# A change to a kernel

A Trainium2 kernel in raw Bass. Each change is traced through the code before it is run; then its result is given, and at the end why.

## The inputs

The reference program's inputs, by name, type and shape:

~~~text
x: float32 [16, 128, 128]
ctx_1024: float32 [16, 77, 128]
g_xattn: float32 [1]
g_ffn: float32 [1]
L0_xattn_Wq: float32 [128, 128]
L0_xattn_Wk: float32 [128, 128]
L0_xattn_Wv: float32 [128, 128]
L0_xattn_gru_wih: float32 [384, 128]
L0_xattn_gru_whh: float32 [384, 128]
L0_xattn_gru_bih: float32 [384]
L0_xattn_gru_bhh: float32 [384]
L0_xattn_slot_norm_w: float32 [128]
L0_xattn_input_norm_w: float32 [128]
L0_ffn_Wg: float32 [128, 8]
L0_ffn_W_in: float32 [8, 128, 512]
L0_ffn_W_out: float32 [8, 256, 128]
~~~

## The kernel

This version passes the check below. Parts that the changes do not touch are left out, as marked.

~~~python
from contextlib import ExitStack
import concourse.bass as bass
from concourse import mybir
F32 = mybir.dt.float32
F32R = mybir.dt.float32r
BF16 = mybir.dt.bfloat16
I32 = mybir.dt.int32
ALU = mybir.AluOpType
ACT = mybir.ActivationFunctionType
AX = mybir.AxisListType
P = 128
D = 128
K = 128
NUM_ITERS = 3
# ... lines 15 to 18 left out
GB = 4
GN = GB * K
TOPK = 2
def flamingo_block(nc, x, ctx_in, g_xattn, g_ffn, Wq, Wk, Wv, wih, whh, bih, bhh, slot_w, input_w, Wg, W_in, W_out,
                   out):
    B, _, _ = x.shape
    M = ctx_in.shape[1]
    E = Wg.shape[1]
    F = W_out.shape[1]
    G = B // GB
    NS = G * NUM_ITERS
    CAP = -(-TOPK * B * K * 5 // (4 * E))
    CH = CAP // P
    WIN = 2 * CAP
# ... lines 33 to 43 left out
    with ExitStack() as st:
        def sb(name, shape, dt=F32):
            return st.enter_context(nc.sbuf_tensor(name, shape, dt))
# ... lines 47 to 49 left out
        windows = nc.dram_tensor("windows", [E * WIN, ROW], F32, kind="Internal").ap()
# ... lines 51 to 71 left out
        cols = sb("cols", [P, 8])
        hcols = sb("hcols", [P, 6])
        rzb = sb("rzb", [P, 2])
# ... lines 75 to 111 left out
        hnb = sb("hnb", [P, GN])
# ... lines 113 to 118 left out
        rows_sb = sb("rows_sb", [P, B, ROW])
        mv1 = sb("mv1", [P, B, 2])
        ve1 = sb("ve1", [P, G, GB])
        rs1 = sb("rs1", [P, B])
        centre = sb("centre", [P, P])
        xw = sb("xw", [P, 2, B, E])
        logit = sb("logit", [P, GB, E])
        srt = sb("srt", [P, GB, E])
        who = sb("who", [P, GB, E], mybir.dt.uint32)
        oh = sb("oh", [P, 2, GB, TOPK, E], BF16)
        osum = sb("osum", [P, TOPK * E])
        before = sb("before", [P, G + 1, TOPK * E], BF16)
        earg = sb("earg", [P, GB, E])
        ex = sb("ex", [P, GB, E])
# ... lines 133 to 141 stand in the diff
        dest_f = sb("dest_f", [P, GB, TOPK])
        dest = sb("dest", [P, B, TOPK], I32)
        cnt = sb("cnt", [P, E])
        start_f = sb("start_f", [P, E])
        start = sb("start", [P, E], I32)
        win = sb("win", [P, 2, CH, ROW])
        winT = sb("winT", [P, 2, CAP])
        act_a = sb("act_a", [P, 2, NA * P])
        hid = sb("hid", [P, 2, FC, CAP])
        y = sb("y", [P, 2, CH, D])
        m_eq = sb("m_eq", [P, CH, E])
        m_t = sb("m_t", [P, CH])
        m_i = sb("m_i", [P, CH])
        m_d = sb("m_d", [P, CH])
# ... lines 156 to 161 left out
        idx = sb("idx", [P, 2, CH], I32)
        bank = [st.enter_context(nc.psum_tensor(f"bank{i}", [P, 512], F32)) for i in range(8)]
        score_ps, turn_ps = bank[0], bank[1]
        hr_ps, hz_ps, hn_ps, xn_ps = bank[4:8]
# ... lines 166 to 171 left out
        names = ("ld_rows ld_wqk ld_wv ld_whh ld_wih ld_wg ld_g consts ident_ok pre_mm pre_act pre_dve cols_ok "
                 "csq_ok csum_ok cms_ok rstdc_ok st0_ok mv0_ok ve0_ok rs0_ok sq0_ok sqe_ok rstd_ready slots0_ok "
                 "hcols_ok biases_ok tg_ok vones_ok "
                 "upd_done upd_out updT_done updT_out state_turned stats_sum sms_ready scores_done scores_out "
                 "scoresT_done nmaxraw_ok nmax_ready exp_done zinv_ok probs_ready asum_ok ainv_ok hn_done hn_out "
                 "r_gate z_gate n_gate r_done z_done rhn_ok narg_ready cand_ready diff_ok gdiff_ok state_ready "
                 "x1_ready st1_ok mv1_ok ve1_ok rs1_ok rows_ready lg_done logit_ok centre_ok wgc_ok std0_ok xw_ok nmr_ok ft earg_ok ex_ok "
                 "oh_ok before_ok rank_out rank_done dest_ok cnt_done start_ok zeroed prefilled scattered "
                 "win_read0 win_read1 winT_done winT_out unit_done gelu_done hid_done outA_done outB_done "
                 "moe idx_ok gate_ok y_ready shared0 shared1 sum_ok out_ready stored ld_win0 ld_win1 ld_wout0 ld_wout1 gate_step w_hi_ok upd_lo_ok hi_ok split_ok").split()
        S = {n: sem(n) for n in names}
# ... lines 183 to 198 left out
        def later(e, first=2):
            return not isinstance(e, int) or e >= first
        def load_shares(eng, g):
            for k, dst in enumerate((slots0, x_tok)):
                r0 = k * T + g * GN
                eng.dma_start(dst[:, g * GB:(g + 1) * GB, :], shares[r0:r0 + GN, :].rearrange("(b p) d -> p b d", p=P))\
# ... lines 205 to 210 left out
        def _(sp):
# ... lines 212 to 233 left out
            for e in range(E):
                dst = windows[e * WIN + CAP:(e + 1) * WIN, :].rearrange("(p c) r -> p (c r)", c=CH)
                sp.dma_start(dst, zeros[:]).then_inc(S["zeroed"], 16)
# ... lines 237 to 241 left out
            def read_window(e, h):
                first = sp.value_load(start[0:1, e:e + 1] if isinstance(e, int) else start[0:1, bass.ds(e, 1)],
# ... lines 244 to 274 left out
        def _(pool):
# ... lines 276 to 281 left out
            pool.tensor_scalar(centre[:], ident[:], -1.0 / D, None, ALU.add).then_inc(S["centre_ok"], 1)
# ... lines 283 to 294 left out
            def power(dst, src, n, done):
                pool.tensor_tensor(dst, src, neg_half[0:dst.shape[0], 0:n], ALU.pow).then_inc(done, 1)
# ... lines 297 to 302 left out
            def rstd_ctx(g):
                c = slice(g * GB, (g + 1) * GB)
                pool.wait_ge(S["csum_ok"], g + 1)
                pool.tensor_scalar(cms[:, c], csum[:, c], 1.0 / D, RMS_EPS, ALU.mult, ALU.add)\
                    .then_inc(S["cms_ok"], 1)
                pool.wait_ge(S["cms_ok"], g + 1)
                power(rstd_c[:, c], cms[:, c], GB, S["rstdc_ok"])
            def split_state(g, before):
                state, hi, lo = (t[:, g * GB:(g + 1) * GB, :].rearrange("p b k -> p (b k)")
                                 for t in (slotsT, state_hi, state_lo))
                pool.tensor_tensor(hi, state, zeros[:, 0:GN], ALU.add).then_inc(S["hi_ok"], 1)
# ... lines 314 to 331 left out
            for g in range(1, G):
                split_first(g)
            def state_diff(s, g):
                pool.wait_ge(S["cand_ready"], s + 1)
                pool.tensor_tensor(diff[:], state_of(g), cand[:], ALU.subtract).then_inc(S["diff_ok"], 1)
            def step(s, g):
                state_diff(s - 1, (g - 1) % G)
                c = slice((g - 2) % G * GB, (g - 2) % G * GB + GB)
                pool.wait_ge(S["sms_ready"], s - 1)
                power(rstd[:, c], sms[:], GB, S["rstd_ready"])
                pool.wait_ge(S["state_ready"], s - 1)
                split_state((g - 2) % G, s + (G - 2))
            state_diff(0, 0)
            with pool.Fori(2, NS - 2, G) as s0:
# ... lines 346 to 365 stand in the diff
                    pool.wait_ge(S["y_ready"], 2 * e + half + 1)
                    for c in range(c0, c1):
                        pool.indirect_dma_start(shares, bass.IndirectOffsetOnAxis(idx[:, e % 2, c:c + 1], 0),
                                                y[:, e % 2, c, :], None, bounds_check=TOPK * T - 1,
                                                oob_is_err=False).then_inc(S[f"shared{e % 2}"], 16)
        @block.scalar
        def _(act):
            def load_x(g):
                act.dma_start(x_tok[:, g * GB:(g + 1) * GB, :],
                              x[g * GB:(g + 1) * GB].rearrange("b p d -> p b d")).then_inc(ld_x[g], 16)
            load_x(0)
            for i, v in enumerate((bih, bhh)):
                act.dma_start(prow[3 * i:3 * i + 3, :], v.rearrange("(c p) -> c p", p=D)).then_inc(S["ld_rows"], 16)
            for g in range(1, G):
# ... lines 380 to 388 left out
            def take(i):
                what, part, bk, who = jobs[i]
                act.wait_ge(S["pre_mm"], i + 1)
                if what == "ctxT":
                    b0, n = CT0[part], NCT[part]
                    src, dst = bank[bk][:, 0:n * M], ctxT[:, b0:b0 + n, :].rearrange("p b m -> p (b m)")
                elif what == "slots0T":
                    src = bank[bk][:]
                    dst = slotsT[:, part * GB:(part + 1) * GB, :].rearrange("p b k -> p (b k)")
                else:
                    src, hi = bank[bk][:, 0:3 * D], {"whhT": whh_hi, "wihT": wih_hi}[what]
                    nc.scalar.activation(hi[:].rearrange("p c d -> p (c d)"), src, ACT.Copy)\
                        .then_inc(S["w_hi_ok"], 1)
                    return
                nc.scalar.activation(dst, src, ACT.Copy).then_inc(S["pre_act"], 1)
            context_squares(0)
            for i in (0, 2, 4, 5):
                take(i)
            context_squares(1)
            for i in (8, 9):
                take(i)
            def exps(s, g):
                par = g % 2
                act.wait_ge(S["nmax_ready"], s + 1)
                if not isinstance(s, int) or s >= 2:
                    act.wait_ge(S["upd_done"], s - 1)
                for j in range(GB):
                    b = g * GB + j
                    last = nc.scalar.activation(probs[:, par, j, :], turn_ps[0:M, j * K:(j + 1) * K], ACT.Exp,
                                                bias=nmax[:, j:j + 1], scale=rstd_c[:, b:b + 1],
                                                accum_out=zsum[:, j:j + 1])
                last.then_inc(S["exp_done"], 1)
# ... lines 421 to 424 left out
                    last = nc.scalar.activation(sjunk[:, j, :], turn_ps[:, j * D:(j + 1) * D], ACT.Square,
                                                accum_out=ssum[:, j:j + 1])
                last.then_inc(S["stats_sum"], 1)
            def candidate(s):
                act.wait_ge(S["narg_ready"], s + 1)
                if not isinstance(s, int) or s >= 1:
                    act.wait_ge(S["state_ready"], s)
                nc.scalar.activation(cand[:], narg[:], ACT.Tanh, bias=cols[:, 2:3]).then_inc(S["cand_ready"], 1)
            def step(s, g, with_stats=True, with_next=True, then=None):
                if with_stats:
                    stats(s)
                if not isinstance(s, int) or s >= 1:
                    candidate(s - 1)
                act.wait_ge(S["updT_done"], s + 1)
# ... lines 439 to 454 stand in the diff
                if not isinstance(s, int) or s >= 1:
                    act.wait_ge(S["gdiff_ok"], s)
                nc.scalar.activation(tz[:], hz_ps[:], ACT.Tanh, bias=rzb[:, 1:2], scale=0.5).then_inc(S["z_done"], 1)
            def rows(g):
                act.wait_ge(S["nmr_ok"], g + 1)
                for b in range(g * GB, (g + 1) * GB):
                    last = nc.scalar.activation(rows_sb[:, b, 0:D], x1[:, b, :], ACT.Identity,
                                                bias=nmr[:, b:b + 1], scale=rs1[:, b:b + 1])
                last.then_inc(S["rows_ready"], 1)
            def route_exp(g):
                act.wait_ge(S["earg_ok"], g + 1)
                act.wait_ge(S["rs1_ok"], g + 1)
                for j in range(GB):
                    last = nc.scalar.activation(ex[:, j, :], earg[:, j, :], ACT.Exp,
                                                scale=rs1[:, g * GB + j:g * GB + j + 1], accum_out=pz[:, j:j + 1])
                last.then_inc(S["ex_ok"], 1)
            exps(0, 0)
            take(10)
            context_squares(2)
            context_squares(3)
            take(13)
            take(17)
            act.wait_ge(S["biases_ok"], 1)
            act.wait_ge(S["ld_g"], 32)
            act.wait_ge(S["tg_ok"], 1)
            nc.scalar.activation(tg[:], gts[:], ACT.Tanh).then_inc(S["tg_ok"], 1)
            for s in range(2):
                step(s, s, with_stats=False)
            with act.Fori(2, NS - 2, G) as s0:
# ... lines 484 to 493 stand in the diff
            def turn_out(e, h):
                act.wait_ge(S["winT_done"], e + 1)
                if later(e):
                    act.wait_ge(S["unit_done"], (e - 1) * UNITS)
                nc.scalar.activation(winT[:, h, 0:4 * P], bank[4][:], ACT.Copy)
                nc.scalar.activation(winT[:, h, 4 * P:CAP], bank[5][:, 0:CAP - 4 * P], ACT.Copy)\
                    .then_inc(S["winT_out"], 1)
            def expert(e0, h, units0, last=False):
                for u in range(UNITS):
                    half = u // FC
                    n = (HALF[half][1] - HALF[half][0]) * P
                    q = units0 + (h * UNITS + u)
                    act.wait_ge(S["unit_done"], q + 1)
                    if later(q):
# ... lines 508 to 528 left out
        def _(pe):
# ... lines 530 to 576 left out
            def score(s, g):
                if not isinstance(s, int) or s >= 1:
                    pe.wait_ge(S["scores_out"], s)
                if not isinstance(s, int) or s >= G:
# ... lines 581 to 598 left out
            def update(s, g):
                pe.wait_ge(S["probs_ready"], s + 1)
                if not isinstance(s, int) or s >= 1:
# ... lines 602 to 620 left out
            def gate_hn(s, g):
                pe.wait_ge(S["split_ok"], s + 1)
                if not isinstance(s, int) or s >= 1:
                    pe.wait_ge(S["hn_out"], s)
                of_state(hn_ps, 2, g, True).then_inc(S["hn_done"], 1)
            def gates_h(s, g):
                if not isinstance(s, int) or s >= 1:
                    pe.wait_ge(S["r_done"], s)
                of_state(hr_ps, 0, g, False)
                if not isinstance(s, int) or s >= 1:
                    pe.wait_ge(S["z_done"], s)
                of_state(hz_ps, 1, g, False)
            def gates_x(s):
# ... lines 634 to 636 left out
                if not isinstance(s, int) or s >= 1:
                    pe.wait_ge(S["narg_ready"], s)
                of_update(xn_ps, 2, True).then_inc(S["n_gate"], 1)
            def logits(g):
                pe.wait_ge(S["state_ready"], NS - G + g + 1)
                pe.wait_ge(S["scores_out"], NS)
                if g:
                    pe.wait_ge(S["logit_ok"], g)
                    pe.wait_ge(S["rank_out"], 1)
                for j in range(GB):
                    last = nc.tensor.matmul(bank[0][:, 384 + j * E:384 + (j + 1) * E], slotsT[:, g * GB + j, :],
                                            score_w[:, 0, M:M + E], start=True, stop=True)
                last.then_inc(S["lg_done"], 1)
            def ranks(g):
                W = TOPK * E
                o = rank_ps(g)
                now = oh[:, g % 2].rearrange("p t k e -> p (t k e)")
                pe.wait_ge(S["before_ok"], g + 1)
                if g:
                    pe.wait_ge(S["rank_out"], g)
                pe.wait_ge(S["oh_ok"], g + 1)
                nc.tensor.matmul(o, ones_b[:], before[:, g, :].unsqueeze(1).to_broadcast([P, GB, W]),
                                 start=True, stop=False)
                for j in range(1, GB):
                    for k in range(j, GB):
                        nc.tensor.matmul(o[:, k * W:(k + 1) * W], ones_b[:], now[:, (j - 1) * W:j * W],
                                         start=False, stop=False, skip_group_check=True)
                nc.tensor.matmul(o, tri[:], now, start=False, stop=True).then_inc(S["rank_done"], 1)
# ... lines 665 to 677 left out
            def step(s, g, stats_before, more=True):
                if not isinstance(s, int) or s >= 2:
                    pe.wait_ge(S["exp_done"], s + 1)
                    turn_state(s - 2, (g - 2) % G)
                update(s, g)
                turn_scores(s + 1, stats_before)
                if more:
                    score(s + 2, (g + 2) % G)
                turn_update(s)
                gate_hn(s, g)
                gates_h(s, g)
                gates_x(s)
            for s in range(2):
                step(s, s, None)
            with pe.Fori(2, NS - 2, G) as s0:
                for k in range(G):
                    step(s0 + k, (k + 2) % G, (S["stats_sum"], s0 + (k - 1)))
            step(NS - 2, 2, (S["x1_ready"], 1), more=False)
            logits(0)
            ranks(0)
            s, g = NS - 1, 3
            pe.wait_ge(S["exp_done"], NS)
            turn_state(s - 2, 1)
# ... lines 701 to 710 stand in the diff
            ranks(2)
            pe.wait_ge(S["x1_ready"], 3)
            turn_state(NS - 1, 3)
            logits(3)
            ranks(3)
            pe.wait_ge(S["before_ok"], G + 1)
            nc.tensor.matmul(bank[7][:, 0:E], ones_b[:], before[:, G, 0:E], start=True, stop=True)\
                .then_inc(S["cnt_done"], 1)
            def turn_window(e, h, dmas):
                pe.wait_ge(S[f"win_read{h}"], dmas)
                if later(e, 1):
                    pe.wait_ge(S["winT_out"], e)
                for c in range(CH):
                    o = bank[4][:, c * P:(c + 1) * P] if c < 4 else bank[5][:, 0:P]
# ... lines 725 to 771 left out
        def _(dve):
# ... lines 773 to 775 left out
            nc.vector.memset(rows_sb[:, :, D + 1:ROW], 0.0).then_inc(S["vones_ok"], 1)
            nc.vector.memset(v_one[:, :, D:D + 1], 1.0).then_inc(S["vones_ok"], 1)
            def norm_x(g):
                dve.wait_ge(ld_x[g], 16)
                for b in range(g * GB, (g + 1) * GB):
                    last = nc.vector.bn_stats(st6[:, b, :], x_tok[:, b, :])
                last.then_inc(S["st0_ok"], 1)
                dve.wait_ge(S["st0_ok"], g + 1)
                for b in range(g * GB, (g + 1) * GB):
                    last = nc.vector.bn_aggr(mv0[:, b, :], st6[:, b, :])
                last.then_inc(S["mv0_ok"], 1)
                c = slice(g * GB, (g + 1) * GB)
                dve.wait_ge(S["mv0_ok"], g + 1)
                nc.vector.tensor_scalar(ve0[:, c], mv0[:, c, 1], LN_EPS, None, ALU.add).then_inc(S["ve0_ok"], 1)
                dve.wait_ge(S["ve0_ok"], g + 1)
                nc.vector.reciprocal(vi0[:, c], ve0[:, c]).then_inc(S["sq0_ok"], 1)
                dve.wait_ge(S["sq0_ok"], 2 * g + 1)
                nc.vector.tensor_tensor(vi0[:, c], vi0[:, c], mv0[:, c, 1], ALU.mult).then_inc(S["sq0_ok"], 1)
                dve.wait_ge(S["sq0_ok"], 2 * g + 2)
                nc.vector.tensor_scalar(sq0[:, c], vi0[:, c], RMS_EPS, None, ALU.add).then_inc(S["sqe_ok"], 1)
            def apply_x(g):
                dve.wait_ge(S["rs0_ok"], g + 1)
                for b in range(g * GB, (g + 1) * GB):
                    last = nc.vector.tensor_scalar(slots0[:, b, :], x_tok[:, b, :], mv0[:, b, 0:1], rs0[:, b:b + 1],
                                                   ALU.subtract, ALU.mult)
                last.then_inc(S["slots0_ok"], 1)
                c = slice(g * GB, (g + 1) * GB)
                nc.vector.tensor_tensor(std0[:, c], ve0[:, c], rs0[:, c], ALU.mult).then_inc(S["std0_ok"], 1)
            def take(i):
# ... lines 805 to 815 left out
                elif what == "params":
                    nc.vector.tensor_copy(cols[:], bank[bk][:, 0:8]).then_inc(S["cols_ok"], 1)
                    dve.wait_ge(S["cols_ok"], 1)
                    nc.vector.tensor_scalar(wvT[:], bank[bk][:, 128:256], cols[:, 7:8], None, ALU.mult)\
                        .then_inc(S["cols_ok"], 1)
                    nc.vector.tensor_scalar(mT[:], bank[bk][:, 256:384], cols[:, 7:8], SCALE, ALU.mult, ALU.mult)\
                        .then_inc(S["pre_dve"], 1)
                elif what == "score_w":
                    b0, n = CT0[part], NCT[part]
                    nc.vector.tensor_scalar(score_w[:, b0:b0 + n, 0:M],
                                            bank[bk][:, 0:n * M].rearrange("p (b m) -> p b m", m=M), cols[:, 6:7],
                                            None, ALU.mult).then_inc(S["pre_dve"], 1)
                else:
                    c = slice(part * GB, (part + 1) * GB)
                    dve.wait_ge(S["rstdc_ok"], part + 1)
                    nc.vector.tensor_tensor(v_one[:, c, 0:D], bank[bk][0:M, :].rearrange("p (b d) -> p b d", d=D),
                                            bc(rstd_c[:, c], D), ALU.mult).then_inc(S["pre_dve"], 1)
            def scale_scores(s, g, x_round=None):
                dve.wait_ge(S["scores_done"], s + 1)
                dve.wait_ge(S["rstd_ready"], s + 1)
                if not isinstance(s, int) or s >= 1:
                    dve.wait_ge(S["scoresT_done"], s)
                src = score_ps[:, 0:GB * (M + E)].rearrange("p (b m) -> p b m", m=M + E)
                if x_round is not None:
                    dve.wait_ge(S["std0_ok"], g + 1)
                    nc.vector.tensor_tensor(xw[:, x_round, g * GB:(g + 1) * GB, :], src[:, :, M:M + E],
                                            bc(std0[:, g * GB:(g + 1) * GB], E), ALU.mult).then_inc(S["xw_ok"], 1)
                nc.vector.tensor_tensor(scores[:], src[:, :, 0:M],
                                        bc(rstd[:, g * GB:(g + 1) * GB], M), ALU.mult).then_inc(S["scores_out"], 1)
            def neg_max(s, g):
                dve.wait_ge(S["scoresT_done"], s + 1)
                nc.vector.tensor_reduce(nmax_raw[:], turn_ps[0:M, :].rearrange("p (b k) -> p b k", k=K), AX.X,
                                        ALU.max, negate=True).then_inc(S["nmaxraw_ok"], 1)
                dve.wait_ge(S["nmaxraw_ok"], s + 1)
                if not isinstance(s, int) or s >= 1:
                    dve.wait_ge(S["exp_done"], s)
                nc.vector.tensor_tensor(nmax[:], nmax_raw[:], rstd_c[:, g * GB:(g + 1) * GB], ALU.mult)\
                    .then_inc(S["nmax_ready"], 1)
            def norm_probs(s, g):
                dve.wait_ge(S["exp_done"], s + 1)
                nc.vector.reciprocal(zinv[:], zsum[:]).then_inc(S["zinv_ok"], 1)
                dve.wait_ge(S["zinv_ok"], s + 1)
                nc.vector.tensor_tensor(probs[:, g % 2], probs[:, g % 2], bc(zinv[:], K), ALU.mult)\
                    .then_inc(S["probs_ready"], 1)
            def norm_update(s):
                dve.wait_ge(S["upd_done"], s + 1)
                for h in range(2):
                    src = bank[2 + h][:].rearrange("p (b w) -> p b w", w=256)[:, :, D]
                    last = nc.vector.tensor_scalar(asum[:, 2 * h:2 * h + 2], src, ATTN_EPS, None, ALU.add)
# ... lines 865 to 868 left out
                if not isinstance(s, int) or s >= 1:
                    dve.wait_ge(S["updT_done"], s)
                for h in range(2):
                    src = bank[2 + h][:].rearrange("p (b w) -> p b w", w=256)[:, :, 0:D]
                    last = nc.vector.tensor_tensor(upd[:, 2 * h:2 * h + 2, :], src, bc(ainv[:, 2 * h:2 * h + 2], D),
                                                   ALU.mult)
                last.then_inc(S["upd_out"], 1)
            def reset_gate(s):
                dve.wait_ge(S["r_done"], s + 1)
                dve.wait_ge(S["hn_out"], s + 1)
                nc.vector.scalar_tensor_tensor(rhn[:], tr[:], 1.0, hnb[:], ALU.add, ALU.mult)\
                    .then_inc(S["rhn_ok"], 1)
            def cand_arg(s):
                dve.wait_ge(S["n_gate"], s + 1)
                dve.wait_ge(S["rhn_ok"], s + 1)
                if not isinstance(s, int) or s >= 1:
                    dve.wait_ge(S["cand_ready"], s)
                nc.vector.tensor_tensor(narg[:], rhn[:], xn_ps[:], ALU.add).then_inc(S["narg_ready"], 1)
# ... lines 887 to 889 left out
            def new_state(s, g):
# ... lines 891 to 893 left out
                nc.vector.scalar_tensor_tensor(gdiff[:], tz[:], 1.0, diff[:], ALU.add, ALU.mult)\
                    .then_inc(S["gdiff_ok"], 1)
                dve.wait_ge(S["gdiff_ok"], s + 1)
                nc.vector.scalar_tensor_tensor(state, gdiff[:], 0.5, cand[:], ALU.mult, ALU.add)\
# ... lines 898 to 901 left out
            def mean_squares(s):
                dve.wait_ge(S["stats_sum"], s - 1)
                nc.vector.tensor_scalar(sms[:], ssum[:], 1.0 / D, RMS_EPS, ALU.mult, ALU.add)\
                    .then_inc(S["sms_ready"], 1)
            def step(s, g, x_round=None):
                scale_scores(s + 1, (g + 1) % G, x_round)
                if not isinstance(s, int) or s >= 1:
                    cand_arg(s - 1)
                norm_update(s)
                neg_max(s + 1, (g + 1) % G)
                low_update(s)
                if not isinstance(s, int) or s >= 1:
                    new_state(s - 1, (g - 1) % G)
                if not isinstance(s, int) or s >= 2:
                    mean_squares(s)
                norm_probs(s + 1, (g + 1) % G)
                reset_gate(s)
            n_ft = [0]
            def link(ins):
                n_ft[0] += 1
                ins.then_inc(S["ft"], 1)
                dve.wait_ge(S["ft"], n_ft[0])
            def residual(g):
                c = slice(g * GB, (g + 1) * GB)
                dve.wait_ge(S["state_turned"], NS - G + g + 1)
                dve.wait_ge(S["tg_ok"], 2)
                nc.vector.scalar_tensor_tensor(x1[:, c, :].rearrange("p b d -> p (b d)"), turn_ps[:], tg[:, 0:1],
                                               x_tok[:, c, :].rearrange("p b d -> p (b d)"), ALU.mult, ALU.add)\
                    .then_inc(S["x1_ready"], 1)
            def moments(g):
                c = slice(g * GB, (g + 1) * GB)
                dve.wait_ge(S["x1_ready"], g + 1)
                for b in range(g * GB, (g + 1) * GB):
                    last = nc.vector.bn_stats(st6[:, b, :], x1[:, b, :])
                link(last)
                for b in range(g * GB, (g + 1) * GB):
# ... lines 938 to 956 stand in the diff
                nc.vector.scalar_tensor_tensor(nmr[:, c], mv1[:, c, 0], -1.0, rs1[:, c], ALU.mult, ALU.mult)\
                    .then_inc(S["nmr_ok"], 1)
            def choose(g):
                q = g % 2
                dve.wait_ge(S["lg_done"], g + 1)
                dve.wait_ge(S["consts"], 8)
                dve.wait_ge(S["xw_ok"], g + 1)
                nc.vector.scalar_tensor_tensor(logit[:], bank[0][:, 384:384 + GB * E]
                                               .rearrange("p (t e) -> p t e", e=E), tg[:, 0:1],
                                               xw[:, 0, g * GB:(g + 1) * GB, :], ALU.mult, ALU.add)\
                    .then_inc(S["logit_ok"], 1)
                dve.wait_ge(S["logit_ok"], g + 1)
                for j in range(GB):
                    last = nc.vector.max(srt[:, j, :], logit[:, j, :])
                link(last)
                for j in range(GB):
                    last = nc.vector.max_index(who[:, j, :], srt[:, j, :], logit[:, j, :])
                link(last)
                nc.vector.tensor_tensor(oh[:, q], eid[:].unsqueeze(1).unsqueeze(1).to_broadcast([P, GB, TOPK, E]),
                                        bc(who[:, :, 0:TOPK], E), ALU.is_equal).then_inc(S["oh_ok"], 1)
                nc.vector.tensor_tensor(earg[:], srt[:], srt[:, :, 0:1].to_broadcast([P, GB, E]), ALU.subtract)\
                    .then_inc(S["earg_ok"], 1)
                nc.vector.tensor_scalar(brow[:], who[:, :, 0:TOPK], float(WIN), CAP - 1.0, ALU.mult, ALU.add)
                dve.wait_ge(S["oh_ok"], g + 1)
                link(nc.vector.tensor_reduce(osum[:], oh[:, q].rearrange("p t k e -> p (k e) t"), AX.X, ALU.add))
                nc.vector.tensor_tensor(before[:, g + 1, :], before[:, g, :], osum[:], ALU.add)\
                    .then_inc(S["before_ok"], 1)
                nc.vector.tensor_copy(rows_sb[:, g * GB:(g + 1) * GB, EX1], who[:, :, 1])
            def route(g):
                c = slice(g * GB, (g + 1) * GB)
                rk = rows_sb[:, c, RK:RK + TOPK]
                dve.wait_ge(S["rank_done"], g + 1)
                nc.vector.tensor_tensor(prod[:], oh[:, g % 2], rank_ps(g)
                                        .rearrange("p (t k e) -> p t k e", k=TOPK, e=E), ALU.mult)\
                    .then_inc(S["rank_out"], 1)
                dve.wait_ge(S["rank_out"], g + 1)
                link(nc.vector.tensor_reduce(rk, prod[:], AX.X, ALU.add))
                nc.vector.tensor_scalar(far[:], rk, float(CAP), FAR, ALU.is_ge, ALU.mult)
                nc.vector.tensor_tensor(dest_f[:, :, 0], brow[:, :, 0], rk[:, :, 0], ALU.subtract)
# ... lines 996 to 1029 stand in the diff
                later_round = dve.snap((s0 - 2) // G)
                for k in range(G):
                    step(s0 + k, (k + 2) % G, x_round=later_round if k == 0 else None)
            s, g = NS - 2, 2
            scale_scores(s + 1, 3)
            cand_arg(s - 1)
            residual(0)
            norm_update(s)
            neg_max(s + 1, 3)
            low_update(s)
# ... lines 1040 to 1076 stand in the diff
            nc.vector.tensor_tensor(start[:], first_row[:], start_f[:], ALU.subtract)\
                .then_inc(S["start_ok"], 1)
            def places(e, h, dma0, shared_before, links0):
                w = win[:, h]
                before = links0 + h * LINKS
                dve.wait_ge(S[f"win_read{h}"], dma0 + 16)
                nc.vector.tensor_tensor(m_eq[:], eid[:].unsqueeze(1).to_broadcast([P, CH, E]),
                                        bc(w[:, :, EX1], E), ALU.is_equal).then_inc(S["gate_step"], 1)
                nc.vector.tensor_scalar(m_b[:], w[:, :, EX1], e_now[:], None, ALU.not_equal)
                dve.wait_ge(S["gate_step"], before + 1)
                nc.vector.tensor_tensor(m_eq[:], m_eq[:], cnt[:].unsqueeze(1).to_broadcast([P, CH, E]),
                                        ALU.mult).then_inc(S["gate_step"], 1)
                nc.vector.tensor_scalar(m_z[:], w[:, :, TOK1], 0.0, FAR, ALU.is_equal, ALU.mult)
                dve.wait_ge(S["gate_step"], before + 2)
                nc.vector.tensor_reduce(m_n[:], m_eq[:], AX.X, ALU.add).then_inc(S["gate_step"], 1)
                nc.vector.tensor_scalar(m_t[:], w[:, :, TOK1], T - 1.0, None, ALU.add)
                nc.vector.scalar_tensor_tensor(m_p[:, :, 0], w[:, :, RK], float(CAP), w[:, :, PR], ALU.is_lt,
                                               ALU.mult)
                dve.wait_ge(S["gate_step"], before + 3)
                nc.vector.tensor_tensor(m_n[:], m_n[:], w[:, :, RK + 1], ALU.add).then_inc(S["gate_step"], 1)
                nc.vector.tensor_scalar(e_now[:], e_now[:], 1.0, None, ALU.add)
                dve.wait_ge(S["gate_step"], before + 4)
                nc.vector.scalar_tensor_tensor(m_p[:, :, 1], m_n[:], float(CAP), w[:, :, PR + 1], ALU.is_lt,
                                               ALU.mult).then_inc(S["gate_step"], 1)
                nc.vector.scalar_tensor_tensor(m_t[:], m_b[:], -float(T), m_t[:], ALU.mult, ALU.add)
                dve.wait_ge(S["gate_step"], before + 5)
                nc.vector.tensor_tensor(m_a[:], m_p[:, :, 0], m_p[:, :, 1], ALU.add)
# ... lines 1104 to 1108 left out
                nc.vector.tensor_tensor(idx[:, h, :], m_t[:], m_z[:], ALU.add).then_inc(S["idx_ok"], 1)
                nc.vector.tensor_scalar(m_a[:], m_a[:], 1e-9, None, ALU.max).then_inc(S["gate_step"], 1)
            def gates(h, links0):
# ... lines 1112 to 1114 left out
                nc.vector.tensor_tensor(m_d[:], m_d[:], m_b[:], ALU.mult).then_inc(S["gate_step"], 1)
                dve.wait_ge(S["gate_step"], before + 8)
                nc.vector.tensor_tensor(m_d[:], m_d[:], m_p[:, :, 1], ALU.add).then_inc(S["gate_step"], 1)
                dve.wait_ge(S["gate_step"], before + 9)
                nc.vector.scalar_tensor_tensor(m_g[:, h, :], m_d[:], tg[:, 1:2], m_i[:], ALU.mult, ALU.mult)\
                    .then_inc(S["gate_ok"], 1)
            def expert(e0, h, units0, dma0, shared0, links0):
                e = e0 + h
                places(e, h, dma0, shared0, links0)
                for u in range(UNITS):
# ... lines 1125 to 1129 left out
                    nc.vector.tensor_tensor(hid[:, h, f, c0:c1], act_a[:, u % 2, 0:c1 - c0],
                                            bank[2 * (u % 2) + 1][:, 0:c1 - c0], ALU.mult).then_inc(S["hid_done"], 1)
                    if u == 0:
                        gates(h, links0)
                for half, (c0, c1) in enumerate(HALF):
                    dve.wait_ge(S["outB_done" if half else "outA_done"], e + 1)
                    dve.wait_ge(S["gate_ok"], e + 1)
                    nc.vector.tensor_tensor(y[:, h, c0:c1, :],
                                            bank[6 + half][:, 0:(c1 - c0) * D].rearrange("p (c d) -> p c d", d=D),
                                            bc(m_g[:, h, c0:c1], D), ALU.mult).then_inc(S["y_ready"], 1)
# ... lines 1140 to 1149 left out
            for g in range(G):
                c = slice(g * GB, (g + 1) * GB)
                dve.wait_ge(ld_share[g], 32)
                nc.vector.tensor_tensor(slots0[:, c, :], slots0[:, c, :], x_tok[:, c, :], ALU.add)\
                    .then_inc(S["sum_ok"], 1)
                dve.wait_ge(S["sum_ok"], g + 1)
                nc.vector.tensor_tensor(x1[:, c, :], x1[:, c, :], slots0[:, c, :], ALU.add)\
# ... lines 1157 to 1176 left out
~~~

## The check

Each version is built for the chip and then run in the instruction-level simulator with its race detector on. The run must end, and the outputs must be finite and agree with the reference within bounds. A version can fail by a data race, a semaphore race, a deadlock, NaN or inf, wrong values, a read of memory that it has not written, or a refusal by the build. The simulator fills memory that was never written with NaN and refuses most reads of bytes that still belong to an earlier tile.

## Change 1, to the kernel above

~~~diff
--- before.py
+++ after.py
@@ -133,9 +133,6 @@
         pz = sb("pz", [P, GB])
         pinv = sb("pinv", [P, GB])
         nmr = sb("nmr", [P, B])
-        nw_i = sb("nw_i", [P, GB], I32)
-        nw_y = sb("nw_y", [P, GB])
-        nw_t = sb("nw_t", [P, GB])
         prod = sb("prod", [P, GB, TOPK, E])
         brow = sb("brow", [P, GB, TOPK])
         far = sb("far", [P, GB, TOPK])
@@ -346,20 +343,25 @@
                 for k in range(G):
                     step(s0 + k, (k + 2) % G)
             state_diff(NS - 3, 1)
-            for g in range(2):
+            def rstd_rows(g):
                 pool.wait_ge(S["ve1_ok"], g + 1)
                 power(rs1[:, g * GB:(g + 1) * GB], ve1[:, g, :], GB, S["rs1_ok"])
-            def place(g):
-                pool.wait_ge(S["dest_ok"], g + 1)
-                if g == 0:
-                    pool.wait_ge(S["zeroed"], 16 * E)
-                for b in range(g * GB, (g + 1) * GB):
+            def place(tiles):
+                for b in tiles:
+                    pool.wait_ge(S["dest_ok"], b // GB + 1)
                     for k in range(TOPK):
                         pool.indirect_dma_start(windows, bass.IndirectOffsetOnAxis(dest[:, b, k:k + 1], 0),
                                                 rows_sb[:, b, :], None, bounds_check=E * WIN - 1,
                                                 oob_is_err=False).then_inc(S["scattered"], 16)
-            for g in range(G):
-                place(g)
+            rstd_rows(0)
+            pool.wait_ge(S["zeroed"], 16 * E)
+            place(range(GB // 2))
+            rstd_rows(1)
+            place(range(GB // 2, GB))
+            for g in range(1, G):
+                if g + 1 < G:
+                    rstd_rows(g + 1)
+                place(range(g * GB, (g + 1) * GB))
             pool.wait_ge(S["prefilled"], 16 * TOPK * G)
             for e in range(E):
                 for half, (c0, c1) in enumerate(HALF):
@@ -439,16 +441,16 @@
                 if not isinstance(s, int) or s >= 1:
                     act.wait_ge(S["n_gate"], s)
                 nc.scalar.activation(upd_hi[:], bank[2][:], ACT.Copy).then_inc(S["updT_out"], 1)
+                if with_next:
+                    exps(s + 1, (g + 1) % G)
+                act.wait_ge(S["hn_done"], s + 1)
+                if not isinstance(s, int) or s >= 1:
+                    act.wait_ge(S["rhn_ok"], s)
+                nc.scalar.activation(hnb[:], hn_ps[:], ACT.Identity, bias=hcols[:, 5:6], scale=0.5)\
+                    .then_inc(S["hn_out"], 1)
                 if then is not None:
                     rows(then)
                     route_exp(then)
-                if with_next:
-                    exps(s + 1, (g + 1) % G)
-                act.wait_ge(S["hn_done"], s + 1)
-                if not isinstance(s, int) or s >= 1:
-                    act.wait_ge(S["rhn_ok"], s)
-                nc.scalar.activation(hnb[:], hn_ps[:], ACT.Identity, bias=hcols[:, 5:6], scale=0.5)\
-                    .then_inc(S["hn_out"], 1)
                 act.wait_ge(S["r_gate"], s + 1)
                 nc.scalar.activation(tr[:], hr_ps[:], ACT.Tanh, bias=rzb[:, 0:1], scale=0.5).then_inc(S["r_done"], 1)
                 act.wait_ge(S["z_gate"], s + 1)
@@ -484,10 +486,10 @@
                 for k in range(G):
                     step(s0 + k, (k + 2) % G)
             step(NS - 2, 2, with_stats=False)
-            step(NS - 1, 3, with_stats=False, with_next=False, then=0)
+            rows(0)
+            route_exp(0)
+            step(NS - 1, 3, with_stats=False, with_next=False, then=1)
             candidate(NS - 1)
-            rows(1)
-            route_exp(1)
             for g in range(2, G):
                 rows(g)
                 route_exp(g)
@@ -701,10 +703,10 @@
             update(s, g)
             gate_hn(s, g)
             turn_update(s)
+            logits(1)
             gates_h(s, g)
+            ranks(1)
             gates_x(s)
-            logits(1)
-            ranks(1)
             pe.wait_ge(S["x1_ready"], 2)
             turn_state(NS - 2, 2)
             logits(2)
@@ -938,19 +940,6 @@
                     last = nc.vector.bn_aggr(mv1[:, b, :], st6[:, b, :])
                 link(last)
                 nc.vector.tensor_scalar(ve1[:, g, :], mv1[:, c, 1], LN_EPS, None, ALU.add).then_inc(S["ve1_ok"], 1)
-            def rstd_newton(g):
-                dve.wait_ge(S["ve1_ok"], g + 1)
-                v = ve1[:, g, :]
-                link(nc.vector.tensor_scalar(nw_i[:], v.bitcast(I32), 1, None, ALU.logical_shift_right))
-                link(nc.vector.tensor_scalar(nw_y[:].bitcast(I32), nw_i[:], -1.0, float(0x5F3759DF), ALU.mult, ALU.add))
-                for i in range(3):
-                    link(nc.vector.tensor_tensor(nw_t[:], nw_y[:], nw_y[:], ALU.mult))
-                    link(nc.vector.scalar_tensor_tensor(nw_t[:], nw_t[:], -0.5, v, ALU.mult, ALU.mult))
-                    dst = rs1[:, g * GB:(g + 1) * GB] if i == 2 else nw_y[:]
-                    last = nc.vector.scalar_tensor_tensor(dst, nw_t[:], 1.5, nw_y[:], ALU.add, ALU.mult)
-                    if i < 2:
-                        link(last)
-                last.then_inc(S["rs1_ok"], 1)
             def shift(g):
                 c = slice(g * GB, (g + 1) * GB)
                 dve.wait_ge(S["rs1_ok"], g + 1)
@@ -996,34 +985,12 @@
                 link(nc.vector.scalar_tensor_tensor(dest_f[:, :, 1], rk[:, :, 1], 1.0, brow[:, :, 1], ALU.add,
                                                     ALU.add))
                 nc.vector.tensor_tensor(dest[:, c, :], dest_f[:], far[:], ALU.add)
+            def probabilities(g):
+                c = slice(g * GB, (g + 1) * GB)
                 dve.wait_ge(S["ex_ok"], g + 1)
                 link(nc.vector.reciprocal(pinv[:], pz[:]))
                 nc.vector.tensor_tensor(rows_sb[:, c, PR:PR + TOPK], ex[:, :, 0:TOPK], bc(pinv[:], TOPK), ALU.mult)\
                     .then_inc(S["dest_ok"], 1)
-            norm_x(0)
-            norm_x(1)
-            apply_x(0)
-            take(1)
-            take(3)
-            take(6)
-            apply_x(1)
-            scale_scores(0, 0, x_round=0)
-            norm_x(2)
-            dve.wait_ge(S["rstdc_ok"], 1)
-            neg_max(0, 0)
-            dve.wait_ge(S["vones_ok"], 2)
-            take(7)
-            norm_x(3)
-            apply_x(2)
-            norm_probs(0, 0)
-            for i in (9, 10, 11, 12):
-                take(i)
-            nc.vector.tensor_scalar(hcols[:], cols[:, 0:6], 0.5, None, ALU.mult).then_inc(S["hcols_ok"], 1)
-            apply_x(3)
-            for i in (14, 15, 16):
-                take(i)
-            dve.wait_ge(S["hcols_ok"], 1)
-            nc.vector.tensor_tensor(rzb[:], hcols[:, 0:2], hcols[:, 3:5], ALU.add).then_inc(S["biases_ok"], 1)
             for s in range(2):
                 step(s, s, x_round=0)
             with dve.Fori(2, NS - 2, G) as s0:
@@ -1040,37 +1007,39 @@
             new_state(s - 1, 1)
             norm_probs(s + 1, 3)
             reset_gate(s)
+            moments(0)
             choose(0)
-            moments(0)
+            shift(0)
+            route(0)
             s, g = NS - 1, 3
             cand_arg(s - 1)
             residual(1)
-            shift(0)
             norm_update(s)
+            moments(1)
+            probabilities(0)
+            choose(1)
             low_update(s)
-            moments(1)
-            route(0)
             state_diff(s - 1, 2)
             new_state(s - 1, 2)
-            choose(1)
             shift(1)
+            route(1)
+            probabilities(1)
             reset_gate(s)
             cand_arg(s)
             residual(2)
-            route(1)
+            moments(2)
+            choose(2)
             state_diff(s, 3)
             new_state(s, 3)
-            moments(2)
-            rstd_newton(2)
+            route(2)
             shift(2)
-            choose(2)
             residual(3)
-            route(2)
             moments(3)
-            rstd_newton(3)
-            shift(3)
+            probabilities(2)
             choose(3)
             route(3)
+            shift(3)
+            probabilities(3)
             dve.wait_ge(S["cnt_done"], 1)
             link(nc.vector.tensor_copy(cnt[:], bank[7][:, 0:E]))
             link(nc.vector.tensor_scalar(start_f[:], cnt[:], float(CAP), None, ALU.min))
~~~

### Trace

**Step 1. Inventory, in the diff's order.**
- Hunk 1: drops the SBUF buffers `nw_i`, `nw_y`, `nw_t`.
- Hunk 2 (Pool): `rstd_rows(g)` now covers all four groups. `place` takes a tile range, waits on `dest_ok` per tile, and group 0 is split around `rstd_rows(1)`.
- Hunk 3 (ScalarE `step`): `rows(then)` and `route_exp(then)` move after `exps` and the `hnb` activation.
- Hunk 4: ScalarE runs group 0's rows before step NS-1, and `then=1`.
- Hunk 5 (PE): `logits(1)` moves before `gates_h`, and `ranks(1)` before `gates_x`.
- Hunk 6 (VectorE): `rstd_newton` removed.
- Hunk 7 (VectorE): `probabilities(g)` split out of `route`. The 24 lines from `norm_x(0)` to the `rzb` instruction are removed.
- Hunk 8 (VectorE): the tail order changes.

**Step 2. Hunks 1 and 6.** The three `nw_*` names are used only in `rstd_newton`, and both of its calls go in hunk 8. Its increments of `rs1_ok` for groups 2 and 3 are taken over by `rstd_rows`, through `power(rs1[...], ve1[:, g, :], GB, S["rs1_ok"])`. Operands are `[128, 4]` in SBUF, as for groups 0 and 1 before. All four `rs1_ok` increments now come from Pool.

**Step 3. Pool order.** Trips by hand: `rstd_rows(0)`; tiles 0, 1 at `dest_ok` 1; `rstd_rows(1)`; tiles 2, 3; then g=1: `rstd_rows(2)`, tiles 4 to 7 at `dest_ok` 2; g=2: `rstd_rows(3)`, tiles 8 to 11 at 3; g=3: tiles 12 to 15 at 4. Does `rstd_rows(2)` ahead of group 1's scatters form a cycle? It waits `ve1_ok` 3 from `moments(2)`, which VectorE issues after `probabilities(1)`; nothing before `moments(2)` waits for a group 1 scatter. `shift(3)` needs `rs1_ok` 4, behind the group 1 scatters, whose `dest_ok` 2 is already given. The `scattered` count is unchanged at 16 tiles times 2. No cycle.

**Step 4. ScalarE and PE tail order.** `rows(0)` waits `nmr_ok` 1, from `shift(0)`, which VectorE issues right after `choose(0)` and before anything of step NS-1. `route_exp(0)` waits `earg_ok` 1 from `choose(0)`. PE's `logits(1)` waits `logit_ok` 1 and `rank_out` 1, from `choose(0)` and `route(0)`; PE has already issued `ranks(0)`. `ranks(1)` waits `oh_ok` 2 from `choose(1)`, which VectorE reaches after `norm_update(NS-1)`, `moments(1)` and `probabilities(0)`; the PE `update` for NS-1 precedes, and `ex_ok` 1 comes from ScalarE before its step NS-1. `rows(1)` inside step NS-1 waits `shift(1)`, which follows `new_state(NS-2, 2)`; its `cand_ready` NS-1 comes from `candidate` earlier in the same ScalarE step. This order can be satisfied.

**Step 5. `probabilities` and the reuse of `ex`, `pz`.** `route_exp(g+1)` overwrites `ex`, `pz`; it waits `earg_ok` of `choose(g+1)`. In the new tail `probabilities(0)` precedes `choose(1)`, `probabilities(1)` precedes `choose(2)`, and `probabilities(2)` precedes `choose(3)`. The order on the queue is kept; completion of those reads is followed by `link` waits in `choose`. `dest` is written by an earlier instruction with no increment; `dest_ok` from `probabilities` is on a later VectorE instruction, so it covers that write.

**Step 6. The removed prologue.** Question: do the calls deleted in hunk 7 reappear anywhere? The header `-996,34 +985,12` matches 24 removals and 2 additions, and the next header's offset (1040 to 1007, that is -33 against -11) matches the net -22. Hunk 8 adds none of `norm_x`, `apply_x`, `take`, `scale_scores(0, 0)`, `neg_max(0, 0)`, `norm_probs(0, 0)`. The definitions stay, but VectorE now goes from its definitions to `for s in range(2): step(s, s, x_round=0)`.

Increments lost with the block: `st0_ok`, `mv0_ok`, `ve0_ok`, `sq0_ok`, `sqe_ok`, `slots0_ok`, `std0_ok`, `cols_ok`, `pre_dve`, `hcols_ok`, `biases_ok`, and the first of `scores_out`, `xw_ok`, `nmaxraw_ok`, `nmax_ready`, `zinv_ok`, `probs_ready`. Buffers left without their writes include `slots0`'s normalised rows, `cols`, `hcols`, `rzb`, `score_w` and `v_one[:, :, 0:D]`.

**Step 7. VectorE's first instruction after the memsets.** `step(0, 0)` calls `scale_scores(1, 1, 0)`, whose first line is `dve.wait_ge(S["scores_done"], 2)`. PE's `score(1, 1)` starts with `if ... s >= 1: pe.wait_ge(S["scores_out"], s)`, so it waits for `scores_out` 1. That increment comes only from `scale_scores`: formerly from call (0, 0), now first from the call that is itself blocked. Could another printed line raise it? `scores_out` is incremented only at the end of `scale_scores`, on VectorE. So VectorE waits for PE's second score and PE's second score waits for VectorE's first output: a cycle.

**Step 8. Other engines.** ScalarE's `exps(0, 0)` waits `nmax_ready` 1, produced only by `neg_max` on VectorE, which sits behind the blocked wait. Even past that, `act.wait_ge(S["biases_ok"], 1)` has lost its only printed increment. Nothing releases them.

**Step 9. Would something fail earlier, such as a read of unwritten memory?** Readers in the printed code sit behind semaphores: `exps` behind `nmax_ready`, `candidate` (with `cols`) and the `rzb`, `hcols` readers behind the ScalarE wait in step 8. PE's preparation waits are left out, so they cannot be checked. Every printed reader stays blocked.

**Step 10. Weighing.** The tail rework closes. The deleted VectorE prologue is met first and on every schedule: `scores_done` 2 against `scores_out` 1, with `nmax_ready` 1 and `biases_ok` 1 unreachable as well. A deadlock is the forecast; a read of unwritten memory is a remote alternative through unseen PE lines.

Verdict before the run: it deadlocks (chance of passing: 2 in 100).

### Result

The version deadlocked.

~~~text
DeadlockException: Deadlock detected!
simulate(): machine quiescent with 37 timeline(s) still parked — deadlock:
  core 0 I-1048: parked on SemWait { wait: SyncWait { sync_type: semaphore, id: 124, ant_name: Some("slots0_ok"), wait_mode: sem_ge_imm, wait_value: Some(1), wait_reg: None }, receive_overhead_ns: 29 }
  core 0 I-1892: parked on SemWait { wait: SyncWait { sync_type: semaphore, id: 136, ant_name: Some("scores_done"), wait_mode: sem_ge_imm, wait_value: Some(2), wait_reg: None }, receive_overhead_ns: 11 }
  core 0 I-225: parked on SemWait { wait: SyncWait { sync_type: semaphore, id: 119, ant_name: Some("ve0_ok"), wait_mode: sem_ge_imm, wait_value: Some(1), wait_reg: None }, receive_overhead_ns: 35 }
[cut]
~~~

## Trying a fix

Steps 6 and 7 found this. I-1892's `scores_done` 2 is VectorE's wait in step 7; I-1048's `slots0_ok` 1 and I-225's `ve0_ok` 1 are increments listed in step 6. The deleted prologue must return before the first `step(s, s, x_round=0)`.

~~~diff
--- before.py
+++ after.py
@@ -992,4 +992,28 @@
                 nc.vector.tensor_tensor(rows_sb[:, c, PR:PR + TOPK], ex[:, :, 0:TOPK], bc(pinv[:], TOPK), ALU.mult)\
                     .then_inc(S["dest_ok"], 1)
+            norm_x(0)
+            norm_x(1)
+            apply_x(0)
+            take(1)
+            take(3)
+            take(6)
+            apply_x(1)
+            scale_scores(0, 0, x_round=0)
+            norm_x(2)
+            dve.wait_ge(S["rstdc_ok"], 1)
+            neg_max(0, 0)
+            dve.wait_ge(S["vones_ok"], 2)
+            take(7)
+            norm_x(3)
+            apply_x(2)
+            norm_probs(0, 0)
+            for i in (9, 10, 11, 12):
+                take(i)
+            nc.vector.tensor_scalar(hcols[:], cols[:, 0:6], 0.5, None, ALU.mult).then_inc(S["hcols_ok"], 1)
+            apply_x(3)
+            for i in (14, 15, 16):
+                take(i)
+            dve.wait_ge(S["hcols_ok"], 1)
+            nc.vector.tensor_tensor(rzb[:], hcols[:, 0:2], hcols[:, 3:5], ALU.add).then_inc(S["biases_ok"], 1)
             for s in range(2):
                 step(s, s, x_round=0)
~~~

The restored calls raise `ve0_ok`, `slots0_ok`, `scores_out` 1, `nmax_ready` 1 and `biases_ok` 1 in the original order, so the start matches the passing kernel. The reordered tail now runs for the first time. Its printed waits close, and `probabilities(g)` precedes `choose(g + 1)`, which protects `earg`, `ex` and `pz`. The main risk is the left-out `rank_ps`: `ranks(1)` now precedes `gates_x`, and a shared bank would race. Chance of passing: 83 in 100.

The patched version passed the check.

The run confirms that restoring the prologue clears the deadlock; the patched version was not run on a chip. It cures the fault: the calls again supply both the increments and the data, no check is loosened, and the change's rework of the tail stays. The forecast's worry about the bank of `rank_ps` rested on a left-out definition, and the run reported no race there. The run tested the tail's hunks together, so none is proven alone.

## Why change 1 failed

The deciding rule is in the code: a wait needs an increment that can be reached. Before the change, the prologue on VectorE's own queue supplied the first increments and wrote the data they guard, ahead of the first `step`. The Trainium skill's page on debugging hangs lists unsatisfiable semaphore waits as a cause of hangs, so a chip would hang too; not run.

The trace in hindsight. The forecast of a deadlock was right. Steps 6 and 7 decided it, and they hold: step 6 found the removed lines absent from the rest of the diff, and step 7 followed the loss to a wait that the message reports.

Two of the reported waits appear in step 6 only as lost increments; the trace did not follow them to a parked waiter, whose lines are left out. The wait for `scores_out` 1 in step 7 is true of the code, though PE likely stopped earlier, on data that the missing calls never prepared.

Step 9 rested partly on left-out lines. The patched version keeps the reordered tail and passes, which bears out steps 2 to 5 in the simulator for the tail as a whole.

To carry over. When a change reworks the end of an engine's program, check that each removed top-level call reappears somewhere, and for every one that does not, list the increments it made, the data it wrote and who still waits for or reads them; a later call that raises the same semaphore does not help if it sits behind the missing count, as `scores_out` shows.
